# A change to a kernel

A Trainium2 kernel in raw Bass. Each change is traced through the code before it is run; then its result is given, and at the end why.

## The inputs

From the reference program:

~~~python
kernel_name = 'mk_decoder_preln_d1_seqx_r4_0f9587'
~~~

The reference program's inputs, by name, type and shape:

~~~text
x: float32 [4, 512, 512]
ctx_512: float32 [4, 512, 128]
L0_attn_wq_w: float32 [512, 512]
L0_attn_wq_b: float32 [512]
L0_attn_wk_w: float32 [512, 128]
L0_attn_wk_b: float32 [128]
L0_attn_wv_w: float32 [512, 128]
L0_attn_wv_b: float32 [128]
L0_attn_o_w: float32 [512, 512]
L0_attn_o_b: float32 [512]
L0_xattn_W: float32 [1, 256]
L0_xattn_b: float32 [1]
L0_ffn_gate_w: float32 [8, 512]
L0_ffn_w1: float32 [8, 512, 704]
L0_ffn_w2: float32 [8, 352, 512]
L0_ffn_sw1: float32 [352, 512]
L0_ffn_sw2: float32 [352, 512]
L0_ffn_sw3: float32 [512, 352]
~~~

## The kernel

This version passes the check below. Parts that the changes do not touch are left out, as marked.

~~~python
from contextlib import ExitStack
import concourse.bass as bass
from concourse import mybir
F32 = mybir.dt.float32
F16 = mybir.dt.float16
BF16 = mybir.dt.bfloat16
I32 = mybir.dt.int32
U32 = mybir.dt.uint32
ALU = mybir.AluOpType
ACT = mybir.ActivationFunctionType
AX = mybir.AxisListType
B, T, D = 4, 512, 512
P = 128
NT = T // P
KC = D // P
HEADS, KVH, DK = 16, 4, 32
REP = HEADS // KVH
# ... lines 18 to 20 left out
TT = TOK // P
RT = (2 * TOK + NE * (P - 1)) // P
ST = TT // 2
FCH = [(0, 128), (128, 128), (256, 96)]
W1N = KC * 2 * FF
W2N = len(FCH) * D
WN = 2 * (W1N + W2N)
WSCALE = 256.0
EPS = 1e-5
MAGIC = 0x5F3759DF
NEWTON = 13
N_LN = 2 + NEWTON
N_ROPE = 4 * 5
# ... lines 34 to 46 stand in the diff
    if not isinstance(value, int):
        eng.sem_inc(carrier, 1)
class Chain:
    def __init__(self, eng, sem, base=0):
        self.eng, self.sem, self.base, self.n = eng, sem, base, 0
    def link(self, ins, carrier=None):
        self.n += 1
        ins.then_inc(self.sem, 1)
        if carrier is None:
            self.eng.wait_ge(self.sem, self.base + self.n)
        else:
            wait_apart(self.eng, self.sem, self.base + self.n, carrier)
def decoder_kernel(nc, x, ctx, wq, wk, wv, bqk, bv, wo, bo, wi, wj, b_x, gate, w1, w2, cosT, sinT,
# ... lines 60 to 64 left out
    with ExitStack() as stack:
        def sb(name, shape, dt):
            return stack.enter_context(nc.sbuf_tensor(name, shape, dt))
        def sem(name):
            return stack.enter_context(nc.semaphore(name))
        W = sb("W", [P, (NE + 1) * WN], F16)
        ident = sb("ident", [P, P], F32)
        stage = sb("stage", [P, W1N + W2N], F32)
        arena = sb("arena", [P, ARENA], F32)
        used = {"w": SLAB * WN // 2, "a": 0}
        Wf = W[:, :].bitcast(F32)
        def take(where, n):
            o = used[where]
            used[where] = o + n
            assert used[where] <= ((NE + 1) * WN // 2 if where == "w" else ARENA), (where, used)
            return (Wf if where == "w" else arena)[:, o:o + n]
        def take16(where, n):
            return take(where, n // 2).bitcast(F16)
        wstage = stage[:, 0:KC * NQKV].rearrange("p (k n) -> p k n", k=KC)
        xb = take("w", NT * D).rearrange("p (t d) -> p t d", t=NT)
# ... lines 85 to 98 stand in the diff
        ctx_sb = take("w", NT * CTX).rearrange("p (t d) -> p t d", t=NT)
        ctxT = take("w", T)
        bo_sb = take("w", D)
        bv_sb = take("w", P)
        wj_sb = take("w", P)
        V = take("w", NT * P).rearrange("p (t d) -> p t d", t=NT)
        ones32 = take("w", DK)
        mk = take("w", P // 2).bitcast(BF16)
        identb = take("w", P // 2).bitcast(BF16)
        m = take("w", NT * HEADS).rearrange("p (t h) -> p t h", t=NT)
        bqk_sb = take("w", 6)
        wi_sb = take("w", 2)
        bx_sb = take("w", 2)
        stats = take("w", NT * 6).rearrange("p (t s) -> p t s", t=NT)
        mv = take("w", NT * 2).rearrange("p (t s) -> p t s", t=NT)
        stats2 = take("w", NT * 6).rearrange("p (t s) -> p t s", t=NT)
        mv2 = take("w", NT * 2).rearrange("p (t s) -> p t s", t=NT)
        nw = take("w", 16).rearrange("p (k t) -> p k t", k=4)
        nw2 = take("w", 16).rearrange("p (k t) -> p k t", k=4)
        sib = take("w", 4)
        lnA = take("w", 4)
        lnB = take("w", 4)
        x2 = take("a", NT * D).rearrange("p (t d) -> p t d", t=NT)
        xr = take("a", NT * D).rearrange("p (t d) -> p t d", t=NT)
        Kst = take16("a", KVH * T).rearrange("p (c t) -> p c t", c=KVH)
        qb = take("a", 2 * T).rearrange("p (s t) -> p s t", s=2)
        t1 = take("a", 2 * T).rearrange("p (s t) -> p s t", s=2)
        sh = take("a", T)
        rot = take("a", T)
        recip = rot
        Vn = sh.rearrange("p (t d) -> p t d", t=NT)
        zero = take("a", D)
        nm_hi = take16("a", T)
        nm_lo = take16("a", T)
        ps = stack.enter_context(nc.psum_tensor("ps", [P, 8, 512], F32))
# ... lines 134 to 136 left out
        par_in = sem("par_in")
# ... lines 138 to 150 left out
        xhi_ok = sem("xhi_ok")
        xlo_ok = sem("xlo_ok")
# ... lines 153 to 156 left out
        v_ok = sem("v_ok")
        ctxT_ps = sem("ctxT_ps")
        ctxT_ok = sem("ctxT_ok")
        si_ps = sem("si_ps")
        sib_ok = sem("sib_ok")
        sj_ps = sem("sj_ps")
        th_ok = sem("th_ok")
        pair_ok = sem("pair_ok")
        m_ok = sem("m_ok")
        mt_ps = sem("mt_ps")
        nmhi_ok = sem("nmhi_ok")
        nmlo_ok = sem("nmlo_ok")
        p_ok = sem("p_ok")
# ... lines 170 to 175 stand in the diff
        x3_ok = sem("x3_ok")
        h3_ok = sem("h3_ok")
        whi_ok = sem("whi_ok")
        wlo_ok = sem("wlo_ok")
        row_in = [sem(f"row_in{i}") for i in range(B)]
        wqkv_hi_ok = sem("wqkv_hi_ok")
        rc_ok = sem("rc_ok")
        ch_ln = sem("ch_ln")
        ch_rope = sem("ch_rope")
        vc_ok = sem("vc_ok")
        ch_op = sem("ch_op")
        b_in = [sem(f"b_in{i}") for i in range(2)]
        x3_in = [sem(f"x3_in{i}") for i in range(2)]
# ... lines 189 to 231 left out
        bx = takeb(2 * D).rearrange("p (s d) -> p s d", s=2)
        bhi = takeb(D).bitcast(F16).rearrange("p (s k t) -> p s k t", s=2, k=KC)
        blo = takeb(D).bitcast(F16).rearrange("p (s k t) -> p s k t", s=2, k=KC)
# ... lines 235 to 238 left out
        yb = takeb(2 * D).rearrange("p (s d) -> p s d", s=2)
        x3b = takeb(2 * D).rearrange("p (s d) -> p s d", s=2)
# ... lines 241 to 265 left out
        g_hi = takeb(KC * NE // 2).bitcast(F16).rearrange("p (k e) -> p k e", k=KC)
        g_lo = takeb(KC * NE // 2).bitcast(F16).rearrange("p (k e) -> p k e", k=KC)
        g_f = EX[:, 0:KC, :]
        rows16 = Wf[:, (NE - 1) * WN // 2:(NE - 1) * WN // 2 + TT * D].rearrange("p (t d) -> p t d", t=TT)
        fb0 = WN // 2
        gd = Wf[:, fb0:fb0 + 4 * D].rearrange("p (s c d) -> p s c d", s=2, c=2)
        ge = Wf[:, fb0 + 4 * D:fb0 + 8 * D].rearrange("p (s c d) -> p s c d", s=2, c=2)
        fin = stage[:, 4 * D:6 * D].rearrange("p (s d) -> p s d", s=2)
        xs = stage[:, 6 * D:8 * D].rearrange("p (s d) -> p s d", s=2)
        def static(v):
            return isinstance(v, int)
        def w_cols(off, o, n, rows_=P):
            return W[0:rows_, off + o:off + o + n] if static(off) else W[0:rows_, bass.ds(off + o, n)]
        def dram_rows(t_, base, n=P):
            return t_[base:base + n, :] if static(base) else t_[bass.ds(base, n), :]
# ... lines 281 to 297 left out
        def has(b, ahead):
            return not static(b) or 0 <= b + ahead < B
        first_rows = -(-(WN // 2) // D)
        units_at = ((), (0,), (1,), (2, 3), (4, 5), (6,), (7,), (8,), (9,), ())
        halves = ((0, 0, W1N, 2 * FF), (W1N, 2 * W1N, W2N, D))
        block = stack.enter_context(nc.Block())
        @block.sync
        def _(sp):
            def load_x(b):
                sp.wait_ge(xt_ok, b * NT)
                sp.dma_start(xb, dram_rows(x_rows, b * T, T).rearrange("(t p) d -> p t d", p=P)).then_inc(x_in, 16)
# ... lines 309 to 312 left out
            def load_stacks(b):
                sp.wait_ge(pair_ok, 2 * PAIRS * b)
                sp.wait_ge(rope_ok, 5 * b + 1)
                for c in range(KVH):
# ... lines 317 to 329 left out
            def load_xr(b):
                sp.wait_ge(st_out, 16 * 2 * NT * b)
                sp.dma_start(xr, dram_rows(x_rows, b * T, T).rearrange("(t p) d -> p t d", p=P)).then_inc(xr_in, 16)
            def store_rows(b):
                for t in range(NT):
                    sp.wait_ge(x3_ok, NT * b + t + 1)
                    sp.dma_start(dram_rows(x3d, b * T + t * P), x2[:, t, :]).then_inc(st_out, 16)
                for t in range(NT):
                    sp.wait_ge(h3_ok, NT * b + t + 1)
                    sp.dma_start(dram_rows(h3d, b * T + t * P), xr[:, t, :]).then_inc(st_out, 16)
            load_x(0)
            for lo, n, src in ((0, D, wq), (D, P, wk), (D + P, P, wv)):
                sp.dma_start(wstage[:, :, lo:lo + n], src.rearrange("(k p) n -> p k n", p=P)).then_inc(wqkv_in, 16)
# ... lines 343 to 349 stand in the diff
            sp.wait_ge(zero_ok, 1)
            with sp.Fori(0, RT) as i:
                sp.dma_start(disp[bass.ds(i * P, P), :], zero).then_inc(zeroed, 16)
            def batch(b):
                load_negmax(b)
                if has(b, 2):
                    load_x(b + 2)
                if has(b, -1):
                    store_rows(b - 1)
                load_xr(b)
                if has(b, 1):
                    load_stacks(b + 1)
                    load_ctx(b + 1)
# ... lines 363 to 370 left out
            def tiles(base, n, mode):
# ... lines 372 to 375 left out
                def load(i, slot):
                    if not (static(i) and i + fb < 2):
                        sp.wait_ge(bt_ps, i + (base - 1))
                    sp.dma_start(bx[:, slot, :], dram_rows(src, i * P + src0)).then_inc(b_in[slot], 16)
                def step(i, k, h):
                    if not static(i) or i + 2 < n:
                        load(i + 2, k)
                    if not static(i) or i >= 2:
# ... lines 384 to 421 left out
        def _(pool):
            pool.memset(ident[:, :], 0.0).then_inc(pz, 1)
            pool.memset(mk, 0.0).then_inc(pz, 1)
# ... lines 425 to 427 left out
            pool.affine_select(out=ident[:, :], in_=ident[:, :], compare_op=ALU.not_equal, fill=1.0, base=0,
                               pattern=[[-1, P]], channel_multiplier=1).then_inc(consts_ok, 1)
            pool.affine_select(out=mk, in_=mk, compare_op=ALU.is_ge, fill=-1e30, base=0,
                               pattern=[[-1, P]], channel_multiplier=1).then_inc(consts_ok, 1)
            pool.wait_ge(consts_ok, 3)
            pool.tensor_copy(identb, ident[:, :]).then_inc(consts_ok, 1)
            def rope_cos(b):
                for k in range(5):
                    pool.wait_ge(qb_ok, 5 * b + k + 1)
                    pool.wait_ge(rope_ok, 5 * b + max(0, k - 1))
                    pool.tensor_tensor(t1[:, k % 2, :], qb[:, k % 2, :], cos_sb, ALU.mult).then_inc(t1_ok, 1)
            def add_bias(b):
                pool.wait_ge(xr_in, 16 * b + 16)
                for t in range(NT):
                    pool.tensor_tensor(xr[:, t, :], xr[:, t, :], bo_sb, ALU.add).then_inc(xrb_ok, 1)
            def select(b):
                for u in range(PAIRS):
                    wait_apart(pool, p_ok, PAIRS * b + u + 1, pool_waits)
# ... lines 446 to 448 left out
            def load_expert(s):
                for h in range(2):
                    if not (static(s) and s == 0):
                        pool.wait_ge(wlo_ok, s * 2 + (h - 1))
                    src = (w1, w2)[h]
                    src = src[s:s + 1] if static(s) else src[bass.ds(s, 1)]
# ... lines 455 to 457 left out
            pool.wait_ge(par_in, 16 * NPAR)
# ... lines 459 to 462 left out
            def batch(b):
                if has(b, 1):
# ... lines 465 to 467 left out
                if has(b, 1):
# ... lines 469 to 492 left out
                for c in range(2):
                    pool.indirect_dma_start(gd[:, t % 2, c, :], None, yd[:, :],
                                            bass.IndirectOffsetOnAxis(ap=slot_i[:, c, ST + t:ST + t + 1], axis=0))\
                        .then_inc(gd_in[t % 2], 16)
                for c in range(2):
                    pool.indirect_dma_start(ge[:, t % 2, c, :], None, yd[:, :],
                                            bass.IndirectOffsetOnAxis(ap=slot_i[:, c, t:t + 1], axis=0))\
                        .then_inc(ge_in[t % 2], 16)
        @block.scalar
        def _(a):
            def project(b):
                a.wait_ge(proj_ok, 7 * b)
# ... lines 505 to 511 stand in the diff
                    a.wait_ge(proj_ok, 7 * b + k + 1)
                    a.wait_ge(rope_ok, 5 * b + max(0, k - 1))
                    a.activation(qb[:, k % 2, :], ps[:, PROJ_BANK[k], :], ACT.Identity,
                                 bias=bqk_sb[:, CHUNK[k]:CHUNK[k] + 1], scale=1.0 / WSCALE).then_inc(qb_ok, 1)
            def context(b):
                a.wait_ge(ctxT_ps, b + 1)
                a.activation(ctxT, ps[:, 4, :], ACT.Copy).then_inc(ctxT_ok, 1)
# ... lines 519 to 524 stand in the diff
                a.wait_ge(mt_ps, b + 1)
                a.wait_ge(nm_in, 32 * b)
                a.activation(nm_hi[0:HEADS, :], ps[0:HEADS, 5, :], ACT.Copy, scale=-1.0).then_inc(nmhi_ok, 1)
            def exps(b):
                for u in range(PAIRS):
                    n = T - P * (u // 2 % NT)
                    a.wait_ge(pair_ok, PAIRS * (2 * b + 1) + u + 1) if static(b) else \
                        a.wait_ge(pair_ok, b * (2 * PAIRS) + (PAIRS + u + 1))
                    if not static(b) or PAIRS * b + u >= 4:
                        if static(b) or u >= 4:
                            a.wait_ge(pv_ok, PAIRS * b + (u - 3))
                        else:
                            a.wait_ge(pv_ok, PAIRS * b)
                    a.activation(pT[:, u % 4, :, 0:n], ps[:, 2 * (u % 2):2 * (u % 2) + 2, 0:n], ACT.Exp, scale=SC)\
                        .then_inc(p_ok, 1)
            def high_part(s, half):
                o, dst, n, _ = halves[half]
                if static(s) and s > SLAB:
                    a.wait_ge(stage_sp[half], (s - SLAB) * 16)
                    if s >= NE - 1:
                        a.wait_ge(sc_out[0], 32 * first_rows)
                    if s == NE:
                        a.wait_ge(sc_out[1], 32 * (TT - first_rows))
                else:
                    a.wait_ge(stage_in[half], s * 16 + 16)
                a.activation(w_cols(s * WN, dst, n), stage[:, o:o + n], ACT.Copy, scale=WSCALE).then_inc(whi_ok, 1)
            a.wait_ge(wqkv_in, 48)
            a.activation(wqkv_hi[:, :, 0:D], wstage[:, :, 0:D], ACT.Copy, scale=WSCALE)
            a.activation(wqkv_hi[:, :, D:NQKV], wstage[:, :, D:NQKV], ACT.Copy, scale=WSCALE).then_inc(wqkv_hi_ok, 1)
            project(0)
            def copy_values(b):
                a.wait_ge(v_ok, 2 * b + 2)
# ... lines 557 to 562 stand in the diff
                    project(b + 1)
                exps(b)
                context(b)
                if has(b, 1):
                    copy_values(b + 1)
                    for half in range(2):
                        high_part(b, half)
            batches(a, batch)
            def router():
                def step(i, k):
                    a.wait_ge(bt_ps, i + 1)
                    if not static(i) or i >= 2:
                        a.wait_ge(lg_ps, i - 1)
                    a.activation(bhi[:, k, :, :], ps[:, 6 * k, :].rearrange("p (k t) -> p k t", k=KC), ACT.Copy)\
# ... lines 577 to 584 left out
            def tiles(base, n, mode):
                fb = base - TT
                def hi_part(i, k):
                    a.wait_ge(bt_ps, i + (base + 1))
                    if static(i) and i + fb < 2:
# ... lines 590 to 592 left out
                    a.activation(bhi[:, k, :, :], ps[:, 0, :].rearrange("p (k t) -> p k t", k=KC), ACT.Copy)\
                        .then_inc(bhi_ok, 1)
                def step(i, k, h):
                    if not static(i) or i < n:
                        a.wait_ge(up_ps, i + (fb + 1))
                        if not static(i) or i + fb >= 2:
                            a.wait_ge(act_ok, i + (fb - 1))
                        a.activation(sil[:, k, :], ps[:, 1 + 2 * k, 0:FF], ACT.Silu, scale=1.0 / WSCALE)\
                            .then_inc(silu_ok, 1)
                    if not static(i) or i + 1 < n:
                        hi_part(i + 1, 1 - k)
                    if not static(i) or 1 <= i <= n:
                        a.wait_ge(at_ps, i + fb)
                        if not static(i) or i + fb >= 3:
                            a.wait_ge(dn_ps, i + (fb - 2))
                        a.activation(ahi[:, 1 - k, :, :], ps[:, 5, 0:3 * P].rearrange("p (k t) -> p k t", k=3), ACT.Copy)\
                            .then_inc(ahi_ok, 1)
                    if mode == "routed" and (not static(i) or i >= 2):
                        a.wait_ge(dn_ps, i + (fb - 1))
                        a.wait_ge(y_out[k], h * 16 + (fb // 2 - 1) * 16)
                        a.activation(yb[:, k, :], ps[:, 6, :], ACT.Copy, scale=1.0 / WSCALE).then_inc(y_ok, 1)
# ... lines 614 to 628 left out
        def _(v):
            def newton(ch, mv_, nw_):
                var, half, tmp, y = (nw_[:, i, :] for i in range(4))
                ch.link(v.tensor_scalar(var, mv_[:, :, 1], EPS, None, ALU.add))
                ch.link(v.tensor_scalar(tmp.bitcast(I32), var.bitcast(I32), 1, None, ALU.arith_shift_right))
                ch.link(v.tensor_scalar(half, var, -0.5, None, ALU.mult))
                ch.link(v.tensor_scalar(y.bitcast(I32), tmp.bitcast(I32), -1, MAGIC, ALU.mult, ALU.add))
                for _ in range(3):
                    ch.link(v.tensor_tensor(tmp, y, y, ALU.mult))
                    ch.link(v.tensor_tensor(tmp, tmp, half, ALU.mult))
                    ch.link(v.scalar_tensor_tensor(out=y, in0=tmp, scalar=1.5, in1=y, op0=ALU.add, op1=ALU.mult))
# ... lines 640 to 648 left out
            def x_stats(b, ch):
                v.wait_ge(x_in, 16 * b + 16)
                norm_stats(ch, xb, stats, mv)
            def x_divide():
                for t in range(NT):
                    v.tensor_scalar(xb[:, t, :], xb[:, t, :], mv[:, t, 0:1], nw[:, 3, t:t + 1], ALU.subtract,
                                    ALU.mult).then_inc(xn_ok, 1)
            def norm_x(b):
                ch = x_chain(b)
                x_stats(b, ch)
                newton(ch, mv, nw)
                x_divide()
            def low_parts_of_rows(b):
# ... lines 662 to 668 stand in the diff
                wait_apart(v, vc_ok, b, v_waits)
                v.wait_ge(kst_in, 16 * 3 * KVH * b)
                v.wait_ge(qst_in, 16 * 3 * REP * b)
                for k, c in enumerate(CHUNK):
                    wait_apart(v, qb_ok, 5 * b + k + 1, v_waits)
                    ch.link(v.stream_shuffle(sh, qb[:, k % 2, :], [(i + DK // 2) % DK for i in range(DK)]))
                    ch.link(v.tensor_tensor(sh, sh, sin_sb, ALU.mult))
                    v.wait_ge(t1_ok, 5 * b + k + 1)
                    ch.link(v.tensor_tensor(rot, t1[:, k % 2, :], sh, ALU.add))
                    ch.link(v.tensor_copy(qk_hi[:, c, :], rot))
                    v.tensor_tensor(qk_lo[:, c, :], rot, qk_hi[:, c, :], ALU.subtract).then_inc(rope_ok, 1)
                    v.wait_ge(rope_ok, 5 * b + k + 1)
                assert ch.n == N_ROPE, ch.n
            def values(b):
                for half in range(2):
                    v.wait_ge(proj_ok, 7 * b + 6 + half)
                    for i in range(2):
                        ins = v.scalar_tensor_tensor(out=Vn[:, 2 * half + i, :],
                                                     in0=ps[:, V_BANK[half], i * P:(i + 1) * P], scalar=1.0 / WSCALE,
                                                     in1=bv_sb, op0=ALU.mult, op1=ALU.add)
                    ins.then_inc(v_ok, 1)
            def maxima(b):
                for u in range(PAIRS):
                    t, hp = u // (HEADS // 2), u % (HEADS // 2)
# ... lines 693 to 709 stand in the diff
                v.tensor_scalar(sib, ps[:, 5, 0:NT], bx_sb[:, 0:1], 0.5, ALU.add, ALU.mult).then_inc(sib_ok, 1)
            def add_output(b, t):
                if t == 0:
# ... lines 713 to 719 stand in the diff
                v.wait_ge(x2_ok, NT * b + NT)
                norm_stats(ch, x2, stats2, mv2)
                newton(ch, mv2, nw2)
                ch.link(v.tensor_tensor(lnB, mv2[:, :, 0], nw2[:, 3, :], ALU.mult))
                v.tensor_scalar(lnA, nw2[:, 3, :], 0.4, 1.0, ALU.mult, ALU.add)
                ch.link(v.tensor_scalar(lnB, lnB, -0.4, 0.3, ALU.mult, ALU.add))
            def form_x3(b, ch):
                v.wait_ge(th_ok, NT * b + NT)
                for t in range(NT):
                    ch.link(v.tensor_scalar(x2[:, t, :], x2[:, t, :], lnA[:, t:t + 1], lnB[:, t:t + 1], ALU.mult,
                                            ALU.add))
                    v.scalar_tensor_tensor(out=x2[:, t, :], in0=th[:, t, :], scalar=0.3, in1=x2[:, t, :],
                                           op0=ALU.mult, op1=ALU.add).then_inc(x3_ok, 1)
            def x3_stats(b, ch):
                v.wait_ge(x3_ok, NT * b + NT)
                norm_stats(ch, x2, stats2, mv2)
                newton(ch, mv2, nw2)
            def form_h3(b, ch):
                for t in range(NT):
                    v.tensor_scalar(xr[:, t, :], x2[:, t, :], mv2[:, t, 0:1], nw2[:, 3, t:t + 1], ALU.subtract,
                                    ALU.mult).then_inc(h3_ok, 1)
                assert ch.n == N_AFTER, ch.n
            def low_part(s, half):
                o, dst, n, _ = halves[half]
                v.wait_ge(whi_ok, s * 2 + (half + 1))
                v.scalar_tensor_tensor(out=w_cols(s * WN, dst + n, n), in0=stage[:, o:o + n], scalar=WSCALE,
                                       in1=w_cols(s * WN, dst, n), op0=ALU.mult, op1=ALU.subtract).then_inc(wlo_ok, 1)
            v.memset(Kst[96:98, :, :], 1.0).then_inc(kones_ok, 1)
            norm_x(0)
            low_parts_of_rows(0)
            v.wait_ge(wqkv_hi_ok, 1)
            v.scalar_tensor_tensor(out=wqkv_lo.rearrange("p k n -> p (k n)"), in0=stage[:, 0:KC * NQKV], scalar=WSCALE,
                                   in1=wqkv_hi.rearrange("p k n -> p (k n)"), op0=ALU.mult,
                                   op1=ALU.subtract).then_inc(wqkv_ok, 1)
            v.wait_ge(par_in, 16 * NPAR)
# ... lines 755 to 760 stand in the diff
                    low_parts_of_rows(b + 1)
                    project(b + 1)
                    values(b + 1)
                ch = after_chain(b - 1) if has(b, -1) else None
                normalise(b, 0)
                if ch:
                    x2_stats(b - 1, ch)
                    form_x3(b - 1, ch)
                normalise(b, 1)
                if ch:
                    x3_stats(b - 1, ch)
                    form_h3(b - 1, ch)
                normalise(b, 2)
# ... lines 774 to 776 left out
                if has(b, 2):
                    xch = x_chain(b + 2)
                    x_stats(b + 2, xch)
                if has(b, 1):
                    low_part(b, 0)
                add_output(b, 1)
                if has(b, 2):
                    newton(xch, mv, nw)
                if has(b, 1):
                    low_part(b, 1)
                add_output(b, 2)
                if has(b, 2):
# ... lines 789 to 799 left out
            rch.link(v.tensor_scalar(g_f, g_f, WSCALE, None, ALU.mult))
            v.memset(ps[96:P, 5, 2 * P:3 * P], 0.0).then_inc(g_ok, 1)
            rch.link(v.tensor_copy(g_hi, g_f))
            v.tensor_tensor(g_lo, g_f, g_hi, ALU.subtract).then_inc(g_ok, 1)
            def router():
                def lo_part(i, k):
                    v.wait_ge(bhi_ok, i + 1)
                    v.tensor_tensor(blo[:, k, :, :], ps[:, 6 * k, :].rearrange("p (k t) -> p k t", k=KC), bhi[:, k, :, :],
                                    ALU.subtract).then_inc(blo_ok, 1)
                def take_logits(i, k):
                    v.wait_ge(lg_ps, i + 1)
                    row = LG[:, i, :] if static(i) else LG[:, bass.ds(i, 1), :].rearrange("p o e -> p (o e)")
                    v.tensor_scalar(row, ps[:, 7 - 2 * k, 0:NE], 1.0 / WSCALE, None, ALU.mult).then_inc(lg_ok, 1)
# ... lines 813 to 823 left out
            def best_two():
# ... lines 825 to 832 left out
                v.tensor_tensor(EX, srt, srt[:, :, 0:1].to_broadcast([P, TT, NE]), ALU.subtract).then_inc(diff_ok, 1)
# ... lines 834 to 838 left out
                v.tensor_tensor(Mb, M1.rearrange("p t e -> p (t e)"), M2.rearrange("p t e -> p (t e)"), ALU.add)\
                    .then_inc(mb_ok, 1)
            def count_pairs():
# ... lines 842 to 844 left out
                for t in range(1, TT):
                    rch.link(v.tensor_tensor(pre[:, t, :], tot[:, t - 1, :], pre[:, t - 1, :], ALU.add))
                rch.link(v.tensor_tensor(nte[:, 0, :], tot[:, TT - 1, :], pre[:, TT - 1, :], ALU.add))
                rch.link(v.tensor_tensor(cmp, it128, nte[:, 0, :].unsqueeze(2).to_broadcast([P, NE, 16]), ALU.is_lt))
                rch.link(v.tensor_reduce(nte[:, 1, :], cmp, AX.X, ALU.add))
                rch.link(v.tensor_copy(nte[:, 2, 0:1], nte[:, 1, 0:1]))
                for e in range(1, NE):
                    rch.link(v.tensor_tensor(nte[:, 2, e:e + 1], nte[:, 2, e - 1:e], nte[:, 1, e:e + 1], ALU.add))
            def place_pairs():
                rch.link(v.tensor_tensor(cmt, itile, nte[:, 2:3, :].to_broadcast([P, RT, NE]), ALU.is_ge))
                rch.link(v.tensor_reduce(toff_f[:, 0:RT], cmt, AX.X, ALU.add))
                rch.link(v.tensor_scalar(toff_f[:, 0:RT], toff_f[:, 0:RT], float(NE - 1), float(WN), ALU.min, ALU.mult))
                v.tensor_scalar(toff[:, 0:RT], toff_f[:, 0:RT], float(WN), None, ALU.add).then_inc(table_ok, 1)
                rch.link(v.tensor_tensor(nte[:, 3, :], nte[:, 2, :], nte[:, 1, :], ALU.subtract))
                rch.link(v.tensor_scalar(nte[:, 3, :], nte[:, 3, :], float(P), None, ALU.mult))
                rch.link(v.tensor_tensor(R, ps[:, 7, 0:TT * NE].rearrange("p (t e) -> p t e", t=TT), pre, ALU.add))
                rch.link(v.tensor_tensor(R, R, nte[:, 3:4, :].to_broadcast([P, TT, NE]), ALU.add))
                for c, one_hot in ((0, M1), (1, M2)):
                    rch.link(v.tensor_tensor(one_hot, one_hot, R, ALU.mult))
                    rch.link(v.tensor_reduce(slot_f[:, c, :], one_hot, AX.X, ALU.add))
                v.tensor_copy(slot_i, slot_f).then_inc(route_ok, 1)
            def weigh_pairs():
                v.wait_ge(e_ok, 1)
                rch.link(v.tensor_reduce(zs[:, 0, :], EX, AX.X, ALU.add))
                rch.link(v.reciprocal(zs[:, 1, :], zs[:, 0, :]))
                for c in range(2):
                    rch.link(v.tensor_tensor(zs[:, 2 + c, :], EX[:, :, c], zs[:, 1, :], ALU.mult))
                rch.link(v.scalar_tensor_tensor(out=zs[:, 0, :], in0=zs[:, 2, :], scalar=1e-20, in1=zs[:, 3, :],
                                                op0=ALU.add, op1=ALU.add))
                rch.link(v.reciprocal(zs[:, 1, :], zs[:, 0, :]))
                for c in range(2):
                    rch.link(v.tensor_tensor(w12[:, c, :], zs[:, 2 + c, :], zs[:, 1, :], ALU.mult))
            def tiles(base, n, mode):
                fb = base - TT
                def lo_part(i, k):
                    v.wait_ge(bhi_ok, i + (base + 1))
                    v.tensor_tensor(blo[:, k, :, :], ps[:, 0, :].rearrange("p (k t) -> p k t", k=KC), bhi[:, k, :, :],
                                    ALU.subtract).then_inc(blo_ok, 1)
                def add_rows(acc, rows, t, k):
                    nonlocal added
                    for c in range(2):
                        ins = v.scalar_tensor_tensor(out=acc, in0=rows[:, k, c, :], scalar=w12[:, c, t:t + 1], in1=acc,
                                                     op0=ALU.mult, op1=ALU.add)
# ... lines 888 to 893 left out
                def step(i, k, h):
                    if not static(i) or i < n:
                        v.wait_ge(silu_ok, i + (fb + 1))
                        if not static(i) or i + fb >= 2:
                            v.wait_ge(at_ps, i + (fb - 1))
                        v.scalar_tensor_tensor(out=act[:, k, :], in0=ps[:, 2 + 2 * k, 0:FF], scalar=1.0 / WSCALE,
                                               in1=sil[:, k, :], op0=ALU.mult, op1=ALU.mult).then_inc(act_ok, 1)
                    if not static(i) or i + 1 < n:
                        lo_part(i + 1, 1 - k)
                    if not static(i) or 1 <= i <= n:
                        v.wait_ge(ahi_ok, i + fb)
                        v.tensor_tensor(alo[:, 1 - k, :, :], ps[:, 5, 0:3 * P].rearrange("p (k t) -> p k t", k=3),
                                        ahi[:, 1 - k, :, :], ALU.subtract).then_inc(alo_ok, 1)
# ... lines 907 to 919 left out
                    if mode != "routed" and i >= 2:
# ... lines 921 to 925 left out
                        v.scalar_tensor_tensor(out=yb[:, k, :], in0=ps[:, 6, :], scalar=1.0 / WSCALE, in1=x3b[:, s, :],
                                               op0=ALU.mult, op1=ALU.add).then_inc(y_ok, 1)
# ... lines 928 to 934 left out
                lo_part(0, base % 2)
                if mode == "shared":
                    best_two()
                    count_pairs()
                pipeline(v, base, n, step)
            router()
            tiles(TT, ST, "shared")
            tiles(TT + ST, RT, "routed")
            tiles(TT + ST + RT, ST, "final")
        @block.tensor
        def _(pe):
            def project(b):
                for t in range(NT):
# ... lines 948 to 960 stand in the diff
                for k, c in enumerate(CHUNK):
                    if k >= 2:
# ... lines 963 to 968 stand in the diff
                            ins = pe.matmul(ps[:, PROJ_BANK[k], :], wpart[:, kc, c * P:(c + 1) * P], xpart[:, kc, :],
                                            start=(n == 0), stop=(n == 3 * KC - 1))
                            n += 1
                    ins.then_inc(proj_ok, 1)
                for half in range(2):
                    pe.wait_ge(qb_ok, 5 * b + (4 + half))
                    for i in range(2):
                        t, n = 2 * half + i, 0
                        for wpart, xpart in terms:
                            for kc in range(KC):
                                ins = pe.matmul(ps[:, V_BANK[half], i * P:(i + 1) * P], xpart[:, kc, t * P:(t + 1) * P],
                                                wpart[:, kc, D + P:NQKV], start=(n == 0), stop=(n == 3 * KC - 1))
                                n += 1
                    ins.then_inc(proj_ok, 1)
            def context(b):
                pe.wait_ge(ctx_ld, 16 * b + 16)
                pe.wait_ge(oT_ok, KVH * b + 3)
                for t in range(NT):
                    ins = pe.transpose(ps[:, 4, t * P:(t + 1) * P], ctx_sb[:, t, :], ident[:, :])
                ins.then_inc(ctxT_ps, 1)
                pe.wait_ge(ctxT_ok, b + 1)
                for t in range(NT):
                    ins = pe.matmul(ps[:, 5, t:t + 1], ctxT[:, t * P:(t + 1) * P], wi_sb[:, 0:1], start=True, stop=True)
                ins.then_inc(si_ps, 1)
                pe.matmul(ps[:, 4, :], wj_sb, ctxT, start=True, stop=True).then_inc(sj_ps, 1)
            def row_scores(b):
                pe.wait_ge(kst_in, 16 * 3 * KVH * b + 16 * 3 * KVH)
                pe.wait_ge(qst_in, 16 * 3 * REP * b + 16 * 3 * REP)
                for u in range(PAIRS):
# ... lines 998 to 1011 stand in the diff
                for t in range(NT):
                    ins = pe.transpose(ps[0:HEADS, 5, t * P:(t + 1) * P], m[:, t, :], ident[:, :])
                ins.then_inc(mt_ps, 1)
            def attend(b):
                LAG = 2
                def products(u):
                    c, j, r2 = u // 8, u // 2 % NT, u % 2
                    n = T - P * j
                    pe.wait_ge(mask_ok, PAIRS * b + (u + 1))
                    if u % 8 == 0:
                        if c == 0:
                            pe.wait_ge(vc_ok, b + 1)
                            pe.wait_ge(th_ok, NT * b)
                            pe.wait_ge(nmlo_ok, b + 1)
                        elif c == 1:
                            if has(b, 1):
                                pe.wait_ge(v_ok, 2 * b + 4)
                        else:
                            pe.wait_ge(oT_ok, KVH * b + (c - 1))
                    for bank, left in ((GROUP_BANK[c], V[:, j, c * DK:(c + 1) * DK]), (GROUP_BANK[c] + 1, ones32)):
                        for i in range(2):
                            r = 2 * r2 + i
                            ins = pe.matmul(ps[r * DK:(r + 1) * DK, bank, P * j:T], left, pT[:, u % 4, i, 0:n],
                                            start=(j == 0), stop=(j == NT - 1), tile_position=(0, r * DK))
                    ins.then_inc(pv_ok, 1)
                pe.wait_ge(nm_in, 32 * b + 32)
                for u in range(PAIRS + LAG):
                    if u < PAIRS:
                        c, j, r2 = u // 8, u // 2 % NT, u % 2
                        if u < 2:
                            pe.wait_ge(m_ok, PAIRS * b + PAIRS)
                        else:
                            pe.wait_ge(p_ok, PAIRS * b + (u - 1))
                        for i in range(2):
                            ins = pe.matmul(ps[:, 2 * (u % 2) + i, 0:T - P * j], Kst[0:98, c, P * j:P * (j + 1)],
                                            Qst[0:98, REP * c + 2 * r2 + i, P * j:T], start=True, stop=True)
                        ins.then_inc(pair_ok, 1)
# ... lines 1049 to 1062 stand in the diff
            project(0)
            pe.wait_ge(par_in, 16 * NPAR)
            def batch(b):
                row_scores(b)
                if has(b, 1):
                    project(b + 1)
                attend(b)
                context(b)
                output(b)
            batches(pe, batch)
            def router():
                def transpose_rows(i, k):
                    pe.wait_ge(row_in[i // NT], 16)
                    if i >= 2:
                        pe.wait_ge(blo_ok, i - 1)
                    for c in range(KC):
                        ins = pe.transpose(ps[:, 6 * k, c * P:(c + 1) * P], rows16[:, i, c * P:(c + 1) * P], ident[:, :])
                    ins.then_inc(bt_ps, 1)
                def logits(i, k):
# ... lines 1082 to 1085 left out
                    for left, g in ((bhi, g_hi), (bhi, g_lo), (blo, g_hi)):
                        for c in range(KC):
                            ins = pe.matmul(ps[:, 7 - 2 * k, 0:NE], left[:, k, c, :], g[:, c, :], start=(n == 0),
                                            stop=(n == 3 * KC - 1))
# ... lines 1090 to 1096 left out
            def tiles(base, n, mode):
                fb = base - TT
                def transpose_rows(i, k, h):
                    pe.wait_ge(b_in[k], 16 * ((i + fb) // 2 + 1) if static(i) else h * 16 + (fb // 2 + 1) * 16)
                    pe.wait_ge(blo_ok, i + base)
                    for c in range(KC):
                        ins = pe.transpose(ps[:, 0, c * P:(c + 1) * P], bx[:, k, c * P:(c + 1) * P], ident[:, :])
                    ins.then_inc(bt_ps, 1)
                def expert_of(i):
                    if mode != "routed":
                        return 0
                    at = toff[0:1, i:i + 1] if static(i) else toff[0:1, bass.ds(i, 1)]
                    return pe.value_load(at, min_val=WN, max_val=NE * WN)
                def up(i, k):
                    off = expert_of(i)
                    pe.wait_ge(blo_ok, i + (base + 1))
                    if not static(i) or i + fb >= 2:
                        pe.wait_ge(act_ok, i + (fb - 1))
                    n = 0
                    for left, part in ((bhi, 0), (bhi, 1), (blo, 0)):
                        for c in range(KC):
                            for g in range(2):
                                ins = pe.matmul(ps[:, 1 + 2 * k + g, 0:FF], left[:, k, c, :],
                                                w_cols(off, part * W1N + c * 2 * FF + g * FF, FF),
                                                start=(n == 0), stop=(n == 3 * KC - 1))
                            n += 1
                    ins.then_inc(up_ps, 1)
                def down(i, k):
                    off = expert_of(i)
                    pe.wait_ge(alo_ok, i + (fb + 1))
                    pe.wait_ge(y_ok, i + fb) if not static(i) or i + fb >= 1 else None
                    n = 0
                    for left, part in ((ahi, 0), (ahi, 1), (alo, 0)):
                        for c, (_, r) in enumerate(FCH):
                            ins = pe.matmul(ps[:, 6, :], left[0:r, k, c, :],
                                            w_cols(off, 2 * W1N + part * W2N + c * D, D, r), start=(n == 0), stop=(n == 8))
                            n += 1
                    ins.then_inc(dn_ps, 1)
                def step(i, k, h):
                    if not static(i) or i < n:
                        up(i, k)
                    if not static(i) or i + 1 < n:
                        transpose_rows(i + 1, 1 - k, h + i % 2 if static(i) else h + k)
                    if not static(i) or 1 <= i <= n:
                        pe.wait_ge(act_ok, i + fb)
                        if not static(i) or i + fb >= 2:
                            pe.wait_ge(alo_ok, i + (fb - 1))
                        for c, (o, r) in enumerate(FCH):
                            ins = pe.transpose(ps[0:r, 5, c * P:(c + 1) * P], act[:, 1 - k, o:o + r], ident[:, :])
                        ins.then_inc(at_ps, 1)
                    if not static(i) or i >= 2:
# ... lines 1148 to 1172 left out
def kernel(**inputs):
# ... lines 1174 to 1183 left out
    w2 = np.concatenate([w2, np.zeros((NE + 1, len(FCH) * P - FF, D), np.float32)], axis=1)
    ins = {
# ... lines 1186 to 1188 left out
        "wo": g["L0_attn_o_w"], "bo": np.broadcast_to(g["L0_attn_o_b"], (P, D)),
# ... lines 1190 to 1198 left out
    aps["out"] = nc.dram_tensor("out_0", (B, T, D), mb.dt.float32, kind="ExternalOutput").ap()
    for name, n in (("h3d", TOK), ("xsd", TOK), ("x3d", TOK), ("disp", RT * P), ("yd", RT * P)):
        aps[name] = nc.dram_tensor(name, (n, D), mb.dt.float32).ap()
# ... lines 1202 to 1204 left out
~~~

## The check

Each version is built for the chip and then run in the instruction-level simulator with its race detector on. The run must end, and the outputs must be finite and agree with the reference within bounds. A version can fail by a data race, a semaphore race, a deadlock, NaN or inf, wrong values, a read of memory that it has not written, or a refusal by the build. The simulator fills memory that was never written with NaN and refuses most reads of bytes that still belong to an earlier tile. The race detector takes semaphore waits and drains, with what follows from them, as order. Queue order serves between TensorE's matmuls and transposes, except in the row-tile case below; on another engine it does not order a compute instruction's write after an earlier compute instruction's read, whatever the distance. It also counts as data races, when nothing orders them, two engines on one PSUM bank and 32-partition quadrant, reads included; two matmuls from different row tiles of one tiling mode into one bank and quadrant; and two Pool instructions in which different Q7 cores both read or both write the same 16 partitions, the cores being counted from each operand's start partition. A wait on an engine's compute instruction covers its earlier compute instructions. Most reads of SBUF or PSUM bytes last written under another tensor's name are refused, padding included.

## Change 1, to the kernel above

~~~diff
--- before.py
+++ after.py
@@ -34,13 +34,15 @@
 N_AFTER = 2 * N_LN + 2 + NT
 SLAB = 3
 ARENA = 9552
-NPAR = 9
+NPAR = 8
 PAIRS = KVH * NT * 2
 CHUNK = [4, 0, 1, 2, 3]
 PROJ_BANK = [6, 7, 6, 7, 6]
 V_BANK = [7, 6]
 GROUP_BANK = [4, 6, 4, 6]
 OUT_BANK = [5, 7, 5, 7]
+ROW_BANK = [0, 2, 6]
+XT_BANK = [6, 7, 0, 1]
 NQKV = D + 2 * P
 def wait_apart(eng, sem, value, carrier):
     eng.wait_ge(sem, value)
@@ -85,14 +87,16 @@
         xparts = take("w", KC * T)
         xhi = xparts[:, 0:KC * T // 2].bitcast(F16).rearrange("p (k t) -> p k t", k=KC)
         xlo = xparts[:, KC * T // 2:].bitcast(F16).rearrange("p (k t) -> p k t", k=KC)
-        oT = xparts.rearrange("p (c t) -> p c t", c=KC)
+        oT_hi, oT_lo = xhi, xlo
         wqkv_hi = take16("w", KC * NQKV).rearrange("p (k n) -> p k n", k=KC)
         wqkv_lo = take16("w", KC * NQKV).rearrange("p (k n) -> p k n", k=KC)
-        wo_sb = take("w", KC * D).rearrange("p (k n) -> p k n", k=KC)
+        wo_hi = take16("w", KC * D).rearrange("p (k n) -> p k n", k=KC)
+        wo_lo = take16("w", KC * D).rearrange("p (k n) -> p k n", k=KC)
         pT = take("w", 4 * 2 * T).rearrange("p (s h q) -> p s h q", s=4, h=2)
         cos_sb = take("w", T)
         sin_sb = take("w", T)
         th = take("w", NT * T).rearrange("p (t m) -> p t m", t=NT)
+        wo_stage = th
         Qst = take16("w", HEADS * T).rearrange("p (h t) -> p h t", h=HEADS)
         qk_hi = take16("w", 5 * T).rearrange("p (c t) -> p c t", c=5)
         qk_lo = take16("w", 5 * T).rearrange("p (c t) -> p c t", c=5)
@@ -170,6 +174,10 @@
         mask_ok = sem("mask_ok")
         pv_ok = sem("pv_ok")
         oT_ok = sem("oT_ok")
+        oTp_ok = sem("oTp_ok")
+        wo_in = sem("wo_in")
+        wo_hi_ok = sem("wo_hi_ok")
+        wo_ok = sem("wo_ok")
         xrb_ok = sem("xrb_ok")
         op_ps = sem("op_ps")
         x2_ok = sem("x2_ok")
@@ -343,7 +351,7 @@
             for dst, src in ((bqk_sb[:, 0:5], bqk), (cos_sb, cosT), (sin_sb, sinT), (bv_sb, bv), (wj_sb, wj),
                              (wi_sb[:, 0:1], wi), (bx_sb[:, 0:1], b_x), (bo_sb, bo)):
                 sp.dma_start(dst, src).then_inc(par_in, 16)
-            sp.dma_start(wo_sb, wo.rearrange("(k p) n -> p k n", p=P)).then_inc(par_in, 16)
+            sp.dma_start(wo_stage, wo.rearrange("(k p) n -> p k n", p=P)).then_inc(wo_in, 16)
             load_ctx(0)
             load_x(1)
             load_stacks(0)
@@ -505,7 +513,7 @@
                 for t in range(NT):
                     a.wait_ge(xt_ok, NT * b + t + 1)
                     a.activation(xhi[:, :, t * P:(t + 1) * P],
-                                 ps[:, 6 + t % 2, :].rearrange("p (k t) -> p k t", k=KC), ACT.Copy).then_inc(xhi_ok, 1)
+                                 ps[:, XT_BANK[t], :].rearrange("p (k t) -> p k t", k=KC), ACT.Copy).then_inc(xhi_ok, 1)
                 if static(b) and b == 0:
                     a.wait_ge(par_in, 16 * NPAR)
                 for k in range(5):
@@ -519,6 +527,8 @@
                 a.wait_ge(sj_ps, b + 1)
                 a.wait_ge(sib_ok, b + 1)
                 a.wait_ge(x3_ok, NT * b)
+                if static(b) and b == 0:
+                    a.wait_ge(wo_ok, 1)
                 for t in range(NT):
                     a.activation(th[:, t, :], ps[:, 4, :], ACT.Tanh, bias=sib[:, t:t + 1], scale=0.5).then_inc(th_ok, 1)
             def negmax(b):
@@ -557,6 +567,8 @@
                 a.wait_ge(pv_ok, PAIRS * b)
                 a.activation(V, Vn, ACT.Copy).then_inc(vc_ok, 1)
             copy_values(0)
+            a.wait_ge(wo_in, 16)
+            a.activation(wo_hi, wo_stage, ACT.Copy, scale=WSCALE).then_inc(wo_hi_ok, 1)
             def batch(b):
                 negmax(b)
                 if has(b, 1):
@@ -662,7 +674,7 @@
                 for t in range(NT):
                     v.wait_ge(xhi_ok, NT * b + t + 1)
                     v.tensor_tensor(xlo[:, :, t * P:(t + 1) * P],
-                                    ps[:, 6 + t % 2, :].rearrange("p (k t) -> p k t", k=KC),
+                                    ps[:, XT_BANK[t], :].rearrange("p (k t) -> p k t", k=KC),
                                     xhi[:, :, t * P:(t + 1) * P], ALU.subtract).then_inc(xlo_ok, 1)
             def project(b):
                 ch = Chain(v, ch_rope, b * N_ROPE)
@@ -693,17 +705,23 @@
                     v.wait_ge(pair_ok, b * (2 * PAIRS) + (u + 1))
                     if u == 0:
                         v.wait_ge(mt_ps, b)
-                    v.tensor_reduce(m[:, t, 2 * hp:2 * hp + 2], ps[:, 2 * (u % 2):2 * (u % 2) + 2, 0:P * (t + 1)],
+                    bank = ROW_BANK[u % 3]
+                    v.tensor_reduce(m[:, t, 2 * hp:2 * hp + 2], ps[:, bank:bank + 2, 0:P * (t + 1)],
                                     AX.X, ALU.max).then_inc(m_ok, 1)
                 v.wait_ge(nmhi_ok, b + 1)
                 v.scalar_tensor_tensor(out=nm_lo[0:HEADS, :], in0=ps[0:HEADS, 5, :], scalar=-1.0,
                                        in1=nm_hi[0:HEADS, :], op0=ALU.mult, op1=ALU.subtract).then_inc(nmlo_ok, 1)
             def normalise(b, c):
                 v.wait_ge(pv_ok, PAIRS * b + (8 * c + 8))
-                v.wait_ge(oT_ok, KVH * b + c)
+                v.wait_ge(oTp_ok, KVH * b + c)
+                rc0 = 2 * c + 1
                 v.reciprocal(recip, ps[:, GROUP_BANK[c] + 1, :]).then_inc(rc_ok, 1)
-                v.wait_ge(rc_ok, KVH * b + (c + 1))
-                v.tensor_tensor(oT[:, c, :], ps[:, GROUP_BANK[c], :], recip, ALU.mult).then_inc(oT_ok, 1)
+                v.wait_ge(rc_ok, b * (2 * KVH) + rc0)
+                v.tensor_tensor(recip, ps[:, GROUP_BANK[c], :], recip, ALU.mult).then_inc(oT_ok, 1)
+                v.wait_ge(oT_ok, KVH * b + (c + 1))
+                v.tensor_copy(oT_hi[:, c, :], recip).then_inc(rc_ok, 1)
+                v.wait_ge(rc_ok, b * (2 * KVH) + (rc0 + 1))
+                v.tensor_tensor(oT_lo[:, c, :], recip, oT_hi[:, c, :], ALU.subtract).then_inc(oTp_ok, 1)
             def context(b):
                 v.wait_ge(si_ps, b + 1)
                 v.wait_ge(th_ok, NT * b)
@@ -713,7 +731,8 @@
                     v.wait_ge(st_out, 16 * 2 * NT * b)
                 v.wait_ge(op_ps, NT * b + (t + 1))
                 v.wait_ge(xrb_ok, NT * b + (t + 1))
-                v.tensor_tensor(x2[:, t, :], ps[:, OUT_BANK[t], :], xr[:, t, :], ALU.add).then_inc(x2_ok, 1)
+                v.scalar_tensor_tensor(out=x2[:, t, :], in0=ps[:, OUT_BANK[t], :], scalar=1.0 / WSCALE,
+                                       in1=xr[:, t, :], op0=ALU.mult, op1=ALU.add).then_inc(x2_ok, 1)
             def after_chain(b):
                 return Chain(v, ch_op, b * N_AFTER)
             def x2_stats(b, ch):
@@ -755,6 +774,9 @@
             project(0)
             values(0)
             norm_x(1)
+            v.wait_ge(wo_hi_ok, 1)
+            v.scalar_tensor_tensor(out=wo_lo, in0=wo_stage, scalar=WSCALE, in1=wo_hi, op0=ALU.mult,
+                                   op1=ALU.subtract).then_inc(wo_ok, 1)
             def batch(b):
                 maxima(b)
                 if has(b, 1):
@@ -948,13 +970,11 @@
                     pe.wait_ge(xn_ok, NT * b + (t + 1))
                     if t < 2:
                         pe.wait_ge(v_ok, 2 * b)
-                        pe.wait_ge(x2_ok, NT * b - NT if has(b, -2) else 0)
-                    else:
-                        pe.wait_ge(xlo_ok, NT * b + (t - 1))
                     for k in range(KC):
-                        ins = pe.transpose(ps[:, 6 + t % 2, k * P:(k + 1) * P], xb[:, t, k * P:(k + 1) * P], ident[:, :])
+                        ins = pe.transpose(ps[:, XT_BANK[t], k * P:(k + 1) * P], xb[:, t, k * P:(k + 1) * P], ident[:, :])
                     ins.then_inc(xt_ok, 1)
-                pe.wait_ge(xlo_ok, NT * b + NT)
+                pe.wait_ge(xlo_ok, NT * b + 1)
+                pe.wait_ge(xhi_ok, NT * b + NT)
                 if static(b) and b == 0:
                     pe.wait_ge(wqkv_hi_ok, 1)
                 terms = ((wqkv_hi, xhi), (wqkv_hi, xlo), (wqkv_lo, xhi))
@@ -963,6 +983,8 @@
                         pe.wait_ge(qb_ok, 5 * b + (k - 1))
                     n = 0
                     for wpart, xpart in terms:
+                        if k == 0 and xpart is xlo:
+                            pe.wait_ge(xlo_ok, NT * b + NT)
                         if static(b) and b == 0 and k == 0 and wpart is wqkv_lo:
                             pe.wait_ge(wqkv_ok, 1)
                         for kc in range(KC):
@@ -998,14 +1020,18 @@
                     t, hp = u // (HEADS // 2), u % (HEADS // 2)
                     if u < 2:
                         pe.wait_ge(p_ok, PAIRS * b)
+                    elif u == 2:
+                        pe.wait_ge(x2_ok, NT * b)
+                        pe.wait_ge(v_ok, 2 * b + 2)
                     else:
-                        pe.wait_ge(m_ok, PAIRS * b + (u - 1))
+                        pe.wait_ge(m_ok, PAIRS * b + (u - 2))
                     for i in range(2):
                         h = 2 * hp + i
-                        o = ps[:, 2 * (u % 2) + i, 0:P * (t + 1)]
+                        bank = ROW_BANK[u % 3] + i
+                        o = ps[:, bank, 0:P * (t + 1)]
                         pe.matmul(o, Qst[0:96, h, t * P:(t + 1) * P], Kst[0:96, h // REP, 0:P * (t + 1)],
                                   start=True, stop=False)
-                        ins = pe.matmul(ps[:, 2 * (u % 2) + i, P * t:P * (t + 1)], identb, mk, start=False, stop=True)
+                        ins = pe.matmul(ps[:, bank, P * t:P * (t + 1)], identb, mk, start=False, stop=True)
                     ins.then_inc(pair_ok, 1)
                 pe.wait_ge(m_ok, PAIRS * b + PAIRS)
                 pe.wait_ge(x2_ok, NT * b)
@@ -1049,14 +1075,19 @@
                     if u >= LAG:
                         products(u - LAG)
             def output(b):
-                pe.wait_ge(oT_ok, KVH * b + KVH)
+                pe.wait_ge(oTp_ok, KVH * b + KVH)
                 pe.wait_ge(sib_ok, b + 1)
+                if static(b) and b == 0:
+                    pe.wait_ge(wo_ok, 1)
                 for t in range(NT):
                     if t >= 2:
                         pe.wait_ge(x2_ok, NT * b + (t - 1))
-                    for c in range(KC):
-                        ins = pe.matmul(ps[:, OUT_BANK[t], :], oT[:, c, t * P:(t + 1) * P], wo_sb[:, c, :],
-                                        start=(c == 0), stop=(c == KC - 1))
+                    n = 0
+                    for opart, wpart in ((oT_hi, wo_hi), (oT_hi, wo_lo), (oT_lo, wo_hi)):
+                        for c in range(KC):
+                            ins = pe.matmul(ps[:, OUT_BANK[t], :], opart[:, c, t * P:(t + 1) * P], wpart[:, c, :],
+                                            start=(n == 0), stop=(n == 3 * KC - 1))
+                            n += 1
                     ins.then_inc(op_ps, 1)
             pe.wait_ge(consts_ok, 4)
             pe.wait_ge(kones_ok, 1)
~~~

### Trace

**Step 1. Hunks in order.**
- Constants: `NPAR` 9→8; `ROW_BANK = [0, 2, 6]`, `XT_BANK = [6, 7, 0, 1]`.
- Buffers: `oT` becomes `oT_hi, oT_lo = xhi, xlo`; `wo_sb` becomes two F16 halves; `wo_stage = th`.
- Semaphores: `oTp_ok`, `wo_in`, `wo_hi_ok`, `wo_ok`.
- SP: the wo load goes to `wo_stage` and counts on `wo_in`.
- ACT: `xhi` reads `XT_BANK[t]`; `context` waits `wo_ok`; `wo_hi` conversion is added.
- DVE: `xlo` bank; `maxima` bank; `normalise` splits into high and low parts with doubled `rc_ok`; `add_output` scales; `wo_lo` is added.
- PE: `project` transposes and waits; `row_scores` over three bank pairs; `output` with three terms.

**Step 2. Parameter count and space.** The tuple lists bqk, cos, sin, bv, wj, wi, b_x, bo: eight DMAs, so 16 * 8 is reached. `wo_hi` plus `wo_lo` take 1024 + 1024 fp32 columns, against 2048 before. `th` is [P, 4, 512], the same shape as the rearranged wo. Every view lies in `W`, so no tensor name changes.

**Step 3. Is wo_stage overwritten while it is being read?** DMA → `wo_in` 16 → ACT `wo_hi` → `wo_hi_ok` 1 → DVE `wo_lo` → `wo_ok` 1. The first tanh writes to `th` follow `a.wait_ge(wo_ok, 1)` in `context(0)`. DVE passed `wo_hi_ok` first, so that wait also covers ACT's own read. The PE waits `wo_ok` in `output(0)`, and this orders both halves before its reads.

**Step 4. Does the start-up order cycle?** ACT reaches `wo_hi` after `copy_values(0)`, which needs `v_ok` 2. DVE has issued `values(0)` before `norm_x(1)` and the new wait. `norm_x(1)` needs `load_x(1)`, which needs `xt_ok` 4, given by the PE in `project(0)`. SP issues the wo load before that `load_x(1)`. DVE then reaches `maxima(0)`, while the PE merely waits in `row_scores(0)`. No edge goes back.

**Step 5. Transposes in project.** Removed: `x2_ok` for t < 2 and `xlo_ok` for t ≥ 2. Who used banks 6, 7, 0, 1 last? For `project(b + 1)` the PE has just passed `m_ok >= PAIRS * b + PAIRS` and `x2_ok >= NT * b` at the end of `row_scores(b)`. That ends every maxima read of the three pairs and the output reads of batch b-1. The four banks differ, so no transpose overwrites another one of the same batch. ACT reads bank t, then DVE reads it after `xhi_ok`; both never read one bank together. In `project(0)` nothing precedes.

**Step 6. First projections.** k = 0 writes bank 6. `xlo_ok >= NT * b + 1` means t = 0 was read by DVE, hence by ACT. `xhi_ok >= NT * b + NT` makes all `xhi` ready. The xlo term waits `xlo_ok >= NT * b + NT`, which lies inside k = 0, so k = 1 in bank 7 comes after the t = 1 reads, and `attend` in banks 0 and 1 after those of t = 2 and 3. Could DVE still be reading banks 7, 0, 1 during the first k = 0 matmuls? Yes, but these write only bank 6.

**Step 7. row_scores by hand.** PAIRS = 32.
- u = 0 takes banks 0-1 and u = 1 banks 2-3, after `p_ok >= 32b`, so the exps of the last batch have left them.
- u = 2 takes 6-7, after `v_ok >= 2b + 2` (value reads) and `x2_ok >= 4b` (bank 7 output). Attention group 3 in banks 6-7 was read by DVE before that output.
- For b = 0, u = 3 reuses 0-1 after `m_ok >= 1`, which is the maximum of u = 0.
- u = 17 (banks 6-7) needs `m_ok` 15, so u = 14 is done; u = 31 (banks 2-3) needs 29, so u = 28 is done.

DVE uses the same `ROW_BANK[u % 3]`; slice 6:8 fits eight banks. Each bank holds a single accumulation group, so `start=True` clears no foreign bits. Can `x2_ok >= 4b` fail to come? `add_output(b, 1)` and `(b, 2)` are printed in the DVE batch body; the t = 3 call is in left-out lines after them. Nothing printed places it behind the next `maxima`.

**Step 8. normalise counts.** For b = 0: c = 0 waits `rc_ok` 1, `oT_ok` 1, `rc_ok` 2; c = 3 waits 7, 4, 8. b = 1 starts at 8 + 1. `rc_ok` rises twice per group, `oT_ok` and `oTp_ok` once. Each read of `recip` or `oT_hi` follows a wait on its writer. The DVE page of the Trainium skill warns that the DRAIN after every DVE op does not make a same-engine read-after-write safe; these waits supply it. The next `reciprocal` waits `oTp_ok >= KVH * b + c`, after the final subtract.

**Step 9. recip shares rot.** Does DVE's next `rot` write pass the last `recip` read? `output` waits `oTp_ok >= KVH * b + KVH`, and `add_output` waits `op_ps`, so DVE is ordered behind its own subtract. In the other direction, each rope step ends with a `rope_ok` wait.

**Step 10. oT_hi and oT_lo on xhi and xlo.** `normalise(b, 0)` waits `pv_ok`, issued by the PE after `project(b + 1)`, so all projection reads are over; matmuls complete in program order. The PE had also waited for ACT's `xhi` writes and DVE's reads there. ACT's next `xhi` write waits on an `xt_ok` that the PE gives after `output(b)`, and that output waited `oTp_ok`. Order holds both ways.

**Step 11. Banks around output.** The attend and context waits on `oT_ok` still mean that both PSUM banks of a group were read: the reciprocal precedes the multiply. Output in banks 5 and 7 follows `oTp_ok` 4 and `sib_ok`; t ≥ 2 waits `x2_ok`.

**Step 12. Values and legality.** hi·hi + hi·lo + lo·hi gives 256 times the product, and `add_output` divides by `WSCALE` before adding `xr`. The 12 matmuls form one group, n = 0 to 11. Operands are F16 from SBUF; DVE takes one PSUM input per instruction.

**Step 13. Weighing.** The riskiest new access is u = 2 of `row_scores` in banks 6-7, closed by `pe.wait_ge(x2_ok, NT * b)` and `pe.wait_ge(v_ok, 2 * b + 2)`. Next comes the early k = 0 matmul, closed by `xlo_ok >= NT * b + 1`. No fault remains in the printed lines; a residual risk lies in left-out users of `rc_ok` or `oT_ok`. The forecast is a pass.

Verdict before the run: it passes the check (chance of passing: 86 in 100).

### Result

The version passed the check.

## Why change 1 passed

A near version failed with a data race:

~~~text
PsumBankConflict: PSUM bank conflict (core 0): PE WRITE(ps) and the earlier DVE READ(ps) both use PSUM bank 6, partitions 0-31, and nothing orders them: the earlier instruction is DVE instruction #60 and engine PE is only synchronized with DVE instructions through #56.
[cut]
~~~

From that version to this one:

~~~diff
--- before.py
+++ after.py
@@ -1023,4 +1023,5 @@
                     elif u == 2:
                         pe.wait_ge(x2_ok, NT * b)
+                        pe.wait_ge(v_ok, 2 * b + 2)
                     else:
                         pe.wait_ge(m_ok, PAIRS * b + (u - 2))
~~~

The tightest place is `row_scores` at u == 2, the first use of the new third pair `ROW_BANK[2]` = 6, so banks 6-7. `V_BANK = [7, 6]`: DVE's `values(b)` reads both banks after its rope work. In batch 0, `row_scores` without the new line has waited by u == 2 only for `kst_in` and `qst_in`, which follow the rope outputs, and for `p_ok` and `x2_ok` at 0; none of these covers `values(0)`. `pe.wait_ge(v_ok, 2 * b + 2)` does. In later batches the PE has already waited for this count of `v_ok` in `attend` of the batch before. `v_ok` rises once per half, twice per batch, so 2b + 2 is the second half of batch b.

The near version differs only by that line and was refused: PE write to bank 6 against DVE #60, with the PE synchronized through #56. `values(0)` issues four instructions, two on bank 7 and then two on bank 6. Likely #56 is the last rope subtract and #60 the last value read; the message does not name the source lines.

The message states the rule: two engines on one bank and partition quadrant need an order. The PSUM page agrees, reporting a `PSUM_COLLISION` on silicon. Before change 1 the row scores used only banks 0-3, so the case did not arise there. The chip itself was not run.

The trace in hindsight. The forecast was right. Step 7 decided it: it put u = 2 in banks 6-7 and tied `v_ok >= 2b + 2` to the value reads, the line whose absence failed the near version. Step 13 named the same access as the riskiest. Recounted: u = 3 needs `m_ok` 1, u = 17 needs 15, u = 31 needs 29; `normalise` for c = 3, b = 0 waits 7, 4, 8.

Step 7 rested on left-out lines for the t = 3 call of `add_output`, and step 13 left open unseen users of `rc_ok` or `oT_ok`; the pass settles both for the simulator.

To carry over. When a loop gains an extra PSUM bank pair, list every other reader of those banks and find the wait before the first trip that covers the last of them; a wait on an earlier instruction of the same engine does not cover its later reads.
